# Second-layer diffusion phase regrouped into four-tile quads, with its semaphores, scratch layout and the hand-over to the Chebyshev loop reworked

A Trainium2 kernel in raw Bass, reviewed for correctness before it was run.

## The reference

~~~python
import numpy as np
import jax
import jax.numpy as jnp
def _softmax(x, axis=-1):
    return jax.nn.softmax(x, axis=axis)
def _gelu(x):
    return jax.nn.gelu(x, approximate=True)
def _silu(x):
    return jax.nn.silu(x)
def _sigmoid(x):
    return jax.nn.sigmoid(x)
def _layernorm(x, axis=-1, eps=1e-05):
    m = jnp.mean(x, axis=axis, keepdims=True)
    v = jnp.var(x, axis=axis, keepdims=True)
    return (x - m) / jnp.sqrt(v + eps)
def _scatter_add(tgt, idx, src, axis=0):
    return tgt.at[idx].add(src)
def _segment_sum(src, seg, n):
    return jax.ops.segment_sum(src, seg, n)
kernel_name = 'mk_adj_resnorm_d4_adj_r2_6883af'
def setup_inputs(seed: int=0):
    np.random.seed(seed)
    _w = jnp.asarray
    def _rec_inputs():
        import jax
        import jax.numpy as jnp
        _gk = jax.random.key(seed)
        x = -0.000929 + 1 * jax.random.normal(jax.random.fold_in(_gk, 1), (4096, 128), jnp.float32)
        _a = jax.random.bernoulli(jax.random.fold_in(_gk, 2), 0.00195312, (4096, 4096))
        _af = _a.astype(jnp.float32)
        adj = _af
        return (x, adj)
    x, adj = _rec_inputs()
    def _L0_gnn_setup():
        import jax, jax.numpy as jnp
        import numpy as np
        N, EMB, HID = (4096, 128, 128)
        key = jax.random.key(seed)
        k1, k2, k3, k4, k5, k6, k7, k8 = jax.random.split(key, 8)
        inlayer = jax.random.normal(k1, (N, EMB), dtype=jnp.float32)
        inlayer2 = jax.random.normal(k2, (N, 2 * EMB), dtype=jnp.float32)
        adj_mat = jax.random.randint(k3, (N, N), 0, 2).astype(jnp.float32)
        W1 = jax.random.normal(k4, (HID, 2 * EMB), dtype=jnp.float32) / np.sqrt(2 * EMB)
        w2 = jax.random.normal(k5, (HID,), dtype=jnp.float32) / np.sqrt(HID)
        b2 = jax.random.normal(k6, (), dtype=jnp.float32) * 0.01
        w3 = jax.random.normal(k7, (HID,), dtype=jnp.float32) / np.sqrt(HID)
        b3 = jax.random.normal(k8, (), dtype=jnp.float32) * 0.01
        return {'inlayer': inlayer, 'inlayer2': inlayer2, 'adj_mat': adj_mat, 'W1': W1, 'w2': w2, 'b2': b2, 'w3': w3, 'b3': b3}
    _L0_gnn_all = _L0_gnn_setup()
    _L0_gnn_in = {k: v for k, v in _L0_gnn_all.items() if k in ('inlayer2', 'W1', 'w2', 'b2', 'w3', 'b3')}
    del _L0_gnn_all
    def _L1_gnn_setup():
        import jax, jax.numpy as jnp
        import numpy as np
        N = 4096
        H = 128
        key = jax.random.key(seed)
        k_x, k_A, k_W = jax.random.split(key, 3)
        x = jax.random.normal(k_x, (N, H), dtype=jnp.float32)
        A = jax.random.uniform(k_A, (N, N), dtype=jnp.float32)
        alpha = jnp.array([0.5], dtype=jnp.float32)
        bound = 1.0 / np.sqrt(H)
        W = jax.random.uniform(k_W, (H, H), dtype=jnp.float32, minval=-bound, maxval=bound)
        b = jnp.zeros((H,), dtype=jnp.float32)
        t = jnp.zeros((1,), dtype=jnp.float32)
        return {'t': t, 'x': x, 'A': A, 'alpha': alpha, 'W': W, 'b': b}
    _L1_gnn_all = _L1_gnn_setup()
    _L1_gnn_in = {k: v for k, v in _L1_gnn_all.items() if k in ('t', 'alpha', 'W', 'b')}
    del _L1_gnn_all
    def _L2_gnn_setup():
        import jax, jax.numpy as jnp
        import numpy as np
        K = 5
        TAU = 0.5
        N = 4096
        IN_DIM = 128
        OUT_DIM = 128
        def _cheb_coeff(k_order: int, tau: float) -> jnp.ndarray:
            ks = jnp.arange(k_order, dtype=jnp.float32)
            x_k = jnp.cos(jnp.pi * (ks + 0.5) / k_order)
            return 2.0 / k_order * jnp.exp(-tau * x_k)
        key = jax.random.key(seed)
        k1, k2, k3 = jax.random.split(key, 3)
        x = jax.random.normal(k1, (N, IN_DIM), dtype=jnp.float32)
        laplacian = jax.random.normal(k2, (N, N), dtype=jnp.float32) / np.sqrt(N)
        limit = np.sqrt(6.0 / (IN_DIM + OUT_DIM))
        theta = jax.random.uniform(k3, (K, IN_DIM, OUT_DIM), dtype=jnp.float32, minval=-limit, maxval=limit)
        return {'x': x, 'laplacian': laplacian, 'theta': theta}
    _L2_gnn_all = _L2_gnn_setup()
    _L2_gnn_in = {k: v for k, v in _L2_gnn_all.items() if k in ('theta',)}
    del _L2_gnn_all
    def _L3_gnn_setup():
        import jax, jax.numpy as jnp
        import numpy as np
        N = 8192
        D = 128
        key = jax.random.key(seed)
        k1, k2 = jax.random.split(key)
        features = jax.random.normal(k1, (N, D), dtype=jnp.float32)
        adj = jax.random.uniform(k2, (N, N), dtype=jnp.float32)
        return {'features': features, 'adj': adj}
    _L3_gnn_all = _L3_gnn_setup()
    _L3_gnn_in = {k: v for k, v in _L3_gnn_all.items() if k in ()}
    del _L3_gnn_all
    return {'x': x, 'adj': adj, 'L0_gnn_inlayer2': _L0_gnn_in['inlayer2'], 'L0_gnn_W1': _L0_gnn_in['W1'], 'L0_gnn_w2': _L0_gnn_in['w2'], 'L0_gnn_b2': _L0_gnn_in['b2'], 'L0_gnn_w3': _L0_gnn_in['w3'], 'L0_gnn_b3': _L0_gnn_in['b3'], 'L1_gnn_t': _L1_gnn_in['t'], 'L1_gnn_alpha': _L1_gnn_in['alpha'], 'L1_gnn_W': _L1_gnn_in['W'], 'L1_gnn_b': _L1_gnn_in['b'], 'L2_gnn_theta': _L2_gnn_in['theta']}
def reference(x, adj, L0_gnn_inlayer2, L0_gnn_W1, L0_gnn_w2, L0_gnn_b2, L0_gnn_w3, L0_gnn_b3, L1_gnn_t, L1_gnn_alpha, L1_gnn_W, L1_gnn_b, L2_gnn_theta):
    import jax
    import jax.numpy as jnp
    def _L0_gnn_ref(inlayer, inlayer2, adj_mat, W1, w2, b2, w3, b3):
        import jax, jax.numpy as jnp
        import numpy as np
        N, EMB, HID = (4096, 128, 128)
        in_fts = jnp.einsum('ne,he->nh', inlayer2, W1)
        f1 = in_fts @ w2 + b2
        f2 = in_fts @ w3 + b3
        logits = f1[:, None] + f2[None, :]
        logits = adj_mat * logits
        bias_mat = -1000000000.0 * (1.0 - (adj_mat > 0).astype(jnp.float32))
        coefs = jax.nn.softmax(jax.nn.leaky_relu(logits, 0.01) + bias_mat, axis=1)
        vals = coefs @ inlayer
        return vals
    def _L1_gnn_ref(t, x, A, alpha, W, b):
        import jax, jax.numpy as jnp
        import numpy as np
        N = 4096
        H = 128
        a = alpha[0]
        A_prime = a * A
        diag = jnp.diagonal(A_prime) + (1.0 - a)
        A_prime = A_prime.at[jnp.arange(N), jnp.arange(N)].set(diag)
        out_degree = A_prime.sum(axis=1)
        inv_deg = jnp.where(out_degree == 0.0, 0.0, 1.0 / out_degree)
        x = inv_deg[:, None] * A_prime @ x
        x = x @ W.T + b
        return jax.nn.relu(x)
    def _L2_gnn_ref(x, laplacian, theta):
        import jax, jax.numpy as jnp
        import numpy as np
        K = 5
        TAU = 0.5
        N = 4096
        IN_DIM = 128
        OUT_DIM = 128
        def _cheb_coeff(k_order: int, tau: float) -> jnp.ndarray:
            ks = jnp.arange(k_order, dtype=jnp.float32)
            x_k = jnp.cos(jnp.pi * (ks + 0.5) / k_order)
            return 2.0 / k_order * jnp.exp(-tau * x_k)
        coeff = _cheb_coeff(K, TAU)
        tx_prev, tx_curr = (x, laplacian @ x)
        tx_list = [tx_prev, tx_curr]
        for _ in range(2, K):
            tx_next = 2.0 * (laplacian @ tx_curr) - tx_prev
            tx_list.append(tx_next)
            tx_prev, tx_curr = (tx_curr, tx_next)
        tx_stack = jnp.stack(tx_list, axis=0)
        return jnp.einsum('kni,kio,k->no', tx_stack, theta, coeff)
    def _L3_gnn_ref(features, adj):
        import jax, jax.numpy as jnp
        import numpy as np
        N = 8192
        D = 128
        return jnp.matmul(adj, features)
    x = _layernorm(x + _L0_gnn_ref(x, L0_gnn_inlayer2, adj, L0_gnn_W1, L0_gnn_w2, L0_gnn_b2, L0_gnn_w3, L0_gnn_b3), axis=-1)
    x = _layernorm(x + _L1_gnn_ref(L1_gnn_t, x, adj, L1_gnn_alpha, L1_gnn_W, L1_gnn_b), axis=-1)
    x = _layernorm(x + _L2_gnn_ref(x, adj, L2_gnn_theta), axis=-1)
    x = _layernorm(x + _L3_gnn_ref(x, adj), axis=-1)
    return x
_drawn_inputs = setup_inputs
def setup_inputs(seed=0):
    import zlib
    import numpy as np
    out = dict(_drawn_inputs(seed))
    spreads = {'L1_gnn_b': (0.0, 0.1)}
    factors = {}
    for name, (base, spread) in spreads.items():
        noise = np.random.default_rng([zlib.crc32(name.encode()), seed]).standard_normal(out[name].shape)
        drawn = base * np.exp(spread * noise) if base else spread * noise
        out[name] = jnp.asarray(drawn.astype(out[name].dtype))
    for name, factor in factors.items():
        out[name] = (out[name] * factor).astype(out[name].dtype)
    return out
~~~

## The kernel before

This version passed the check below.

Parts that the change does not touch are left out, as marked.

~~~python
from contextlib import ExitStack
import numpy as np
import concourse.bass as bass
from concourse import mybir
def gnn_kernel(nc, adj_blocks, x_nodes, in2_t, w1, w23, wt, theta, row_params, out):
    fp32 = mybir.dt.float32
    fp16 = mybir.dt.float16
    fp8 = mybir.dt.float8e4
    i32 = mybir.dt.int32
    ALU = mybir.AluOpType
    ACT = mybir.ActivationFunctionType
    AX = mybir.AxisListType
    RMAX = bass.bass_isa.ReduceOp.max
    N = 4096
    D = 128
    P = 128
    T = N // P
    ORDERS = theta.shape[1]
    EPS = 1e-5
    SLOPE = 0.01
    TAU = 0.5
    COEFF = [2.0 / ORDERS * float(np.exp(-TAU * np.cos(np.pi * (k + 0.5) / ORDERS))) for k in range(ORDERS)]
    EXPONENT_BITS = 0x7F800000
    PART_TOP = 2.0 ** 15
    TINY = 1e-30
    PAIRS = 8
    LOGIT_LIMIT = 32.0
    LOW_LIMIT = 4000.0
    SPAN = 1024
    SPANS = N // SPAN
    SPAN_TILES = SPAN // P
    LOAD_TILES = 2
    LOADS = SPANS * T // LOAD_TILES
    LOADS_PER_SPAN = T // LOAD_TILES
    SLOTS = 4
    ADJ_SEMS = 8
    DX = D + 1
    PER_BANK = 3
    SPAN_BANKS = -(-SPAN_TILES // PER_BANK)
    QUAD = 4
    QUADS = T // QUAD
    WIDE = QUAD * D
    GW = 2 * D + 1
    with ExitStack() as ctx:
        def sb(name, shape, dt=fp32):
            return ctx.enter_context(nc.sbuf_tensor(name, shape, dt))
        def sem(name):
            return ctx.enter_context(nc.semaphore(name))
        adj8 = sb("adj8", [P, T * N], fp8)
        adj3 = adj8[:, :].rearrange("p (t n) -> p t n", t=T)
        in2 = adj8[:, (T - 8) * N:].bitcast(fp32).rearrange("p (e n) -> p e n", e=2)
        xh = sb("xh", [P, T * DX])
        x3 = xh[:, :].rearrange("p (t d) -> p t d", t=T)
        h2t = xh[:, 0:N]
        h = sb("h", [P, N])
        h3d = h[:, :].rearrange("p (t d) -> p t d", t=T)
        work = sb("work", [P, 8208])
        expo = work[:, 0:SLOTS * SPAN].rearrange("p (s n) -> p s n", s=SLOTS)
        weight = work[:, SLOTS * SPAN:2 * SLOTS * SPAN].rearrange("p (s n) -> p s n", s=SLOTS)
        gparts = work[:, 0:T * GW // 2].bitcast(fp16).rearrange("p (t w) -> p t w", t=T)
        g_own = work[:, 4112:4112 + N].rearrange("p (t d) -> p t d", t=T)
        parts = [work[:, base:base + N].bitcast(fp16).rearrange("p (m q w) -> p m q w", m=QUADS, q=2)
                 for base in (0, 4112)]
        tmp = sb("tmp", [P, 1536])
        xr = tmp[:, 0:SPAN_TILES * D].rearrange("p (t d) -> p t d", t=SPAN_TILES)
        mix = tmp[:, 1024:1024 + D]
        v_cols = tmp[:, 0:4]
        v1_wide = tmp[:, 512:512 + 2 * P].rearrange("p (e n) -> p e n", e=2)
        w2_wide = tmp[:, 1024:1024 + P]
        squares = tmp[:, 0:(ORDERS + 1) * D]
        w1_sb = sb("w1_sb", [P, 2 * P])
        w23_sb = sb("w23_sb", [P, 2])
        wt_sb = sb("wt_sb", [P, D])
        th = sb("th", [P, ORDERS * D])
        th_scaled = sb("th_scaled", [P, (ORDERS - 1) * D])
        rows = sb("rows", [P, 3 + D])
        b2_col, b3_col, alpha_col, bias_row = rows[:, 0:1], rows[:, 1:2], rows[:, 2:3], rows[:, 3:3 + D]
        ident = sb("ident", [P, P])
        ones = sb("ones", [P, P])
        xsum = sb("xsum", [P, D])
        f1_cols = sb("f1_cols", [P, T])
        f2_cols = sb("f2_cols", [P, T])
        q_cols = sb("q_cols", [P, T])
        low_cols = sb("low_cols", [P, T])
        eps_col = sb("eps_col", [P, 1])
        isolated = sb("isolated", [P, SPAN_TILES])
        denom = sb("denom", [P, SPAN_TILES])
        inv_denom = sb("inv_denom", [P, SPAN_TILES])
        stats = sb("stats", [P, 6 * 2])
        mv = sb("mv", [P, 2 * SPAN_TILES])
        mv3 = mv[:, :].rearrange("p (t k) -> p t k", k=2)
        std = sb("std", [P, SPAN_TILES])
        rstd = sb("rstd", [P, SPAN_TILES])
        deg = sb("deg", [P, T])
        limits = sb("limits", [P, 8])
        flag = sb("flag", [P, 1], i32)
        lift_cols = sb("lift_cols", [P, T])
        stage = work[:, 0:2 * LOAD_TILES * SPAN].rearrange("p (s t n) -> p s t n", s=2, t=LOAD_TILES)
        diag = work[:, 4096:4096 + SPAN].rearrange("p (t n) -> p t n", t=SPAN_TILES)
        run_max = work[:, 4096:4096 + SPAN]
        row_max = work[:, 5120:5120 + SPAN]
        exp_up, exp_low = run_max, row_max
        careful_weight = work[:, 6144:6144 + SPAN]
        up_row = work[:, 7168:7168 + SPAN]
        small = sb("small", [P, 16])
        scales = sb("scales", [P, 16])
        S_G, INV_SG, ONE_MINUS_A, S4, GROW, INV_GROW = [scales[:, n:n + 1] for n in range(6)]
        OWN = scales[:, 13:14]
        EV, SUB, EV0, SUB0 = [scales[:, n:n + 1] for n in range(6, 10)]
        S_K = {4: S4, 3: scales[:, 10:11], 2: scales[:, 11:12], 1: scales[:, 12:13]}
        bank = [ctx.enter_context(nc.psum_tensor(f"bank{n}", [P, WIDE], fp32)) for n in range(8)]
# ... lines 112 to 164 left out
        diff_done = sem("diff_done")
        diff_low = sem("diff_low")
        diff_read = sem("diff_read")
        var1_ready = sem("var1_ready")
        std1_ready = sem("std1_ready")
        h2_ready = sem("h2_ready")
        h2t_done = sem("h2t_done")
        h2t_copied = sem("h2t_copied")
# ... lines 173 to 180 left out
        var2_ready = sem("var2_ready")
        std2_ready = sem("std2_ready")
        out_ready = sem("out_ready")
        block = ctx.enter_context(nc.Block())
        def adj_target(load):
            c, j = load // LOADS_PER_SPAN, load % LOADS_PER_SPAN * LOAD_TILES
            return adj3[:, j:j + LOAD_TILES, c * SPAN:(c + 1) * SPAN]
        def wait_adj(eng, load):
            eng.wait_ge(adj_in[load % ADJ_SEMS], 16 * (load // ADJ_SEMS + 1))
        def att_acc(c, t, cols=slice(0, DX)):
            b = SPAN_BANKS * (c % 2) + t // PER_BANK
            base = t % PER_BANK * DX
            return bank[b][:, base + cols.start:base + cols.stop]
        LIMITS_AT = 24
        STD_AT = 20
        def turned_slot(c):
            return h[:, c % 2 * WIDE:(c % 2 + 1) * WIDE]
        def out_slot(c):
            return h[:, (2 + c % 2) * WIDE:(3 + c % 2) * WIDE]
        old_b = h[:, 4 * WIDE:5 * WIDE]
        new_b = h[:, 5 * WIDE:6 * WIDE]
        @block.sync
        def _(sp):
            for e in range(2):
                sp.dma_start(in2[:, e, :], in2_t[:, e, :]).then_inc(in2_in[e], 16)
            sp.dma_start(x3[:, :, 0:D], x_nodes).then_inc(x_in, 16)
            def load_residual(c):
                if c >= 1:
                    sp.wait_ge(h1_ready, SPAN_TILES * c)
                else:
                    sp.wait_ge(norms_done, 1)
                sp.dma_start(xr, x_nodes[:, c * SPAN_TILES:(c + 1) * SPAN_TILES, :]).then_inc(xr_in, 16)
# ... lines 213 to 215 left out
            with sp.If(sp.value_load(flag[0:1, 0:1], min_val=0, max_val=1)):
                sp.wait_ge(h1_ready, T)
                for c in range(SPANS):
# ... lines 219 to 221 left out
                    for sweep in range(2):
# ... lines 223 to 225 left out
                        with sp.Fori(0, PAIRS) as pair:
                            for s in range(2):
                                source = sp.snap(pair * 2 + s)
                                if sweep == 0:
                                    sp.wait_ge(careful_used[s], c * PAIRS + pair + 1)
                                else:
                                    sp.wait_ge(careful_ready, c * T + pair * 2 * LOAD_TILES + 1)
                                sp.dma_start(stage[:, s, :, :], adj_blocks[c, source, :, :, :])\
# ... lines 234 to 239 left out
            for s in range(2):
                sp.wait_ge(out_stored[s], 16 * QUADS // 2)
        @block.gpsimd
        def _(pool):
            nc.gpsimd.memset(ones[:, :], 1.0).then_inc(const_ready, 1)
            nc.gpsimd.memset(eps_col[:, :], EPS).then_inc(const_ready, 1)
            nc.gpsimd.memset(ident[:, :], 0.0).then_inc(const_ready, 1)
            pool.wait_ge(const_ready, 3)
            nc.gpsimd.affine_select(out=ident[:, :], in_=ident[:, :], compare_op=ALU.not_equal, fill=1.0,
                                    base=0, pattern=[[-1, P]], channel_multiplier=1).then_inc(const_ready, 1)
            nc.gpsimd.memset(x3[:, :, D:DX], 1.0).then_inc(const_ready, 1)
            for load in range(LOADS):
                if load == LOADS_PER_SPAN - 4:
                    pool.wait_ge(f1_row_done, QUADS)
                if load >= ADJ_SEMS:
                    wait_adj(pool, load - ADJ_SEMS)
# ... lines 256 to 266 left out
            pool.wait_ge(deg_max, 1)
            nc.gpsimd.partition_all_reduce(small[:, 9:10], small[:, 8:9], P, RMAX).then_inc(pool_reduced, 1)
        @block.scalar
        def _(act):
# ... lines 271 to 273 left out
            act.wait_ge(v_done, 1)
            nc.scalar.copy(v_cols, bank[6][:, 0:4]).then_inc(v_ready, 1)
            act.wait_ge(v_done, 2)
            nc.scalar.copy(v1_wide, bank[7][:, 0:2 * P].rearrange("p (e n) -> p e n", e=2)).then_inc(v_ready, 1)
            act.wait_ge(weights_in[2], 16)
            for c in range(QUADS):
                act.wait_ge(f1_row_done, c + 1)
                nc.scalar.activation(h[:, c * WIDE:(c + 1) * WIDE], bank[c % 4][:, :], ACT.Identity,
                                     bias=b2_col).then_inc(f1_row_ready, 1)
            act.wait_ge(part_scale_var, 1)
            nc.scalar.activation(small[:, 4:6], small[:, 2:4], ACT.Sqrt).then_inc(part_scale_root, 1)
            act.wait_ge(f_cols_ready, 1)
            act.wait_ge(f_cols_ready, 2)
            nc.scalar.activation(q_cols[:, :], f2_cols[:, :], ACT.Exp, scale=SLOPE).then_inc(q_ready, 1)
            act.wait_ge(f1_row_ready, QUADS)
            for c in range(SPANS):
                for j in range(T):
# ... lines 291 to 293 left out
                    nc.scalar.activation(expo[:, n % SLOTS, :], h[:, c * SPAN:(c + 1) * SPAN], ACT.Exp,
                                         bias=f2_cols[:, j:j + 1], scale=1.0 - SLOPE).then_inc(expo_ready, 1)
                    if c >= 1 and j == STD_AT:
                        act.wait_ge(var_ready, c)
                        nc.scalar.activation(std[:, :], mv3[:, :, 1], ACT.Sqrt, bias=eps_col[:, :])\
                            .then_inc(std_ready, 1)
            act.wait_ge(var_ready, SPANS)
            nc.scalar.activation(std[:, :], mv3[:, :, 1], ACT.Sqrt, bias=eps_col[:, :]).then_inc(std_ready, 1)
            act.wait_ge(flag_ready, 1)
            with act.If(act.value_load(flag[0:1, 0:1], min_val=0, max_val=1)):
                for c in range(SPANS):
                    act.wait_ge(rows_ready, c + 1)
                    with act.Fori(0, T) as j:
                        act.wait_ge(careful_ready, c * T + j + 1)
                        nc.scalar.activation(exp_up, up_row, ACT.Exp, bias=f2_cols[:, bass.ds(j, 1)])
                        nc.scalar.activation(exp_low, h[:, bass.ds(c * SPAN, SPAN)], ACT.Exp,
                                             bias=low_cols[:, bass.ds(j, 1)]).then_inc(exps_ready, 1)
                    act.wait_ge(careful_var, c + 1)
                    nc.scalar.activation(std[:, :], mv3[:, :, 1], ACT.Sqrt, bias=eps_col[:, :])\
                        .then_inc(careful_std, 1)
            for m in range(QUADS):
                act.wait_ge(turn_done, m + 1)
                if m >= 2:
                    act.wait_ge(g_done, m - 1)
                nc.scalar.copy(tmp[:, m % 2 * WIDE:(m % 2 + 1) * WIDE], bank[m % 2][:, :])\
                    .then_inc(turn_copied, 1)
                act.wait_ge(g_done, m + 1)
                nc.scalar.mul(g_own[:, m * QUAD:(m + 1) * QUAD, :], bank[4 + m % 2][:, :]
                              .rearrange("p (t d) -> p t d", t=QUAD), OWN).then_inc(g_copied, 1)
            for t in range(T + 3):
                if t < T:
                    act.wait_ge(diff_done, t + 1)
                    if t >= 2:
                        act.wait_ge(diff_read, t - 1)
                    nc.scalar.copy(tmp[:, t % 2 * DX:(t % 2 + 1) * DX], bank[t % 4][:, D:GW]).then_inc(diff_low, 1)
                if 1 <= t <= T:
                    act.wait_ge(var1_ready, t)
                    nc.scalar.activation(std[:, (t - 1) % 2:(t - 1) % 2 + 1], mv3[:, (t - 1) % 2, 1:2], ACT.Sqrt,
                                         bias=eps_col[:, :]).then_inc(std1_ready, 1)
                if t >= 6 and t % QUAD == 2:
                    m = t // QUAD - 1
                    act.wait_ge(h2t_done, m + 1)
                    nc.scalar.copy(h2t[:, m * WIDE:(m + 1) * WIDE], bank[4 + m % 2][:, :]).then_inc(h2t_copied, 1)
            act.wait_ge(theta_ready, 1)
            for q in range(ORDERS):
                k = ORDERS - 2 - q
                for c in range(QUADS):
                    n = q * QUADS + c
                    act.wait_ge(acc_done, n + 1)
                    if n >= 2:
                        act.wait_ge(back_done, n - 1)
                    scale = EV if k >= 1 else EV0 if k == 0 else 1.0
                    nc.scalar.mul(turned_slot(n), bank[n % 2][:, :], scale).then_inc(acc_copied, 1)
                    if k <= 0:
                        r = (q - ORDERS + 2) * QUADS + c
                        act.wait_ge(var2_ready, r + 1)
                        nc.scalar.activation(std[:, 0:QUAD], mv3[:, 0:QUAD, 1], ACT.Sqrt, bias=eps_col[:, :])\
                            .then_inc(std2_ready, 1)
        @block.vector
        def _(dve):
            steps = [0]
            def step(ins):
                steps[0] += 1
                ins.then_inc(dve_step, 1)
                dve.wait_ge(dve_step, steps[0])
            tt, ts, stt = nc.vector.tensor_tensor, nc.vector.tensor_scalar, nc.vector.scalar_tensor_tensor
            dve.wait_ge(const_ready, 5)
            dve.wait_ge(weights_in[1], 16)
            ts(w2_wide, ones[:, :], w23_sb[:, 0:1], None, ALU.mult).then_inc(w2_wide_ready, 1)
            dve.wait_ge(weights_in[2], 16)
            dve.wait_ge(f_cols_done, 1)
            f_psum = bank[6][:, 64:64 + 2 * T].rearrange("p (t k) -> p t k", k=2)
            ts(f1_cols[:, :], f_psum[:, :, 0], b2_col, None, ALU.add).then_inc(f_cols_ready, 1)
            ts(f2_cols[:, :], f_psum[:, :, 1], b3_col, None, ALU.add).then_inc(f_cols_ready, 1)
            dve.wait_ge(f_cols_ready, 2)
            step(nc.vector.reduce_max(limits[:, 0:1], f1_cols[:, :], AX.X))
# ... lines 370 to 378 left out
            dve.wait_ge(weights_in[4], 16)
            dve.wait_ge(f1_row_done, QUADS)
            dve.wait_ge(v_ready, 2)
            step(tt(squares[:, 0:D], wt_sb[:, :], wt_sb[:, :], ALU.mult))
            for k in range(ORDERS):
                step(ts(th[:, k * D:(k + 1) * D], th[:, k * D:(k + 1) * D], COEFF[k], None, ALU.mult))
            tt(squares[:, D:], th[:, :], th[:, :], ALU.mult).then_inc(squares_ready, 1)
            dve.wait_ge(norms_done, 1)
            step(nc.vector.reduce_max(small[:, 0:1], bank[5][:, 0:D], AX.X))
# ... lines 388 to 390 left out
            step(ts(small[:, 0:2], small[:, 0:2], D / PART_TOP ** 2, TINY, ALU.mult, ALU.max))
            nc.vector.reciprocal(small[:, 2:4], small[:, 0:2]).then_inc(part_scale_var, 1)
            dve.wait_ge(part_scale_root, 1)
            step(ts(small[:, 10:12].bitcast(i32), small[:, 4:6].bitcast(i32), EXPONENT_BITS, None, ALU.bitwise_and))
# ... lines 395 to 425 left out
            def att_norm(c, t):
                ts(h3d[:, c * SPAN_TILES + t, :], xr[:, t, :], mv3[:, t, 0:1], rstd[:, t:t + 1],
                   ALU.subtract, ALU.mult).then_inc(h1_ready, 1)
            dve.wait_ge(q_ready, 1)
            for c in range(SPANS):
                for j in range(T):
# ... lines 432 to 437 left out
                    stt(weight[:, n % SLOTS, :], expo[:, n % SLOTS, :], q_cols[:, j:j + 1],
                        adj3[:, j, c * SPAN:(c + 1) * SPAN], ALU.max, ALU.mult).then_inc(weight_ready, 1)
                    if c >= 1:
                        if j == 3:
# ... lines 442 to 449 left out
            dve.wait_ge(limits_reduced, 1)
            ts(flag[:, :], limits[:, 4:5], LOGIT_LIMIT, None, ALU.is_gt).then_inc(flag_ready, 1)
            dve.wait_ge(weight_used, SPANS * T)
            att_scalars(SPANS - 1)
# ... lines 454 to 459 left out
            with dve.If(dve.value_load(flag[0:1, 0:1], min_val=0, max_val=1)):
# ... lines 461 to 471 left out
                MAX_STEPS, WEIGH_STEPS = PAIRS * 2 * (LOAD_TILES - 1), T
                CHUNK_STEPS = SPAN_TILES - 1 + 2 + MAX_STEPS + 5 + WEIGH_STEPS + 2 * SPAN_BANKS + 1 \
                    + 4 * SPAN_TILES - 1 + 1
                for c in range(SPANS):
# ... lines 476 to 510 left out
                    cstep(tt(up_row, f1_row, row_max, ALU.subtract))
                    stt(f1_row, f1_row, SLOPE, row_max, ALU.mult, ALU.subtract).then_inc(rows_ready, 1)
                    dve.wait_ge(rows_ready, c + 1)
                    weigh_base = taken[1] + taken[0]
                    with dve.Fori(0, PAIRS) as pair:
                        for s in range(2):
                            dve.wait_ge(careful_in[s], ((2 * c + 1) * PAIRS + pair + 1) * 16)
                            for u in range(LOAD_TILES):
                                k = s * LOAD_TILES + u
                                dve.wait_ge(exps_ready, c * T + pair * 2 * LOAD_TILES + k + 1)
                                tt(exp_up, exp_up, exp_low, ALU.max).then_inc(careful_step, 1)
                                dve.wait_ge(careful_step, weigh_base + pair * 2 * LOAD_TILES + k + 1)
                                dve.wait_ge(careful_multiplied, c * T + pair * 2 * LOAD_TILES + k + 1)
# ... lines 524 to 529 left out
                    for t in range(SPAN_TILES):
                        cstep(stt(mix, xsum[:, :], isolated[:, t:t + 1], att_acc(0, t, slice(0, D)), ALU.mult, ALU.add))
                        cstep(stt(xr[:, t, :], mix, inv_denom[:, t:t + 1], xr[:, t, :], ALU.mult, ALU.add))
                        cstep(nc.vector.bn_stats(stats[:, 0:6], xr[:, t, :]))
                        one = nc.vector.bn_aggr(mv3[:, t, :], stats[:, 0:6])
                        if t < SPAN_TILES - 1:
                            cstep(one)
                    one.then_inc(careful_var, 1)
                    dve.wait_ge(careful_var, c + 1)
                    dve.wait_ge(careful_std, c + 1)
                    cstep(nc.vector.reciprocal(rstd[:, :], std[:, :]))
                    for t in range(SPAN_TILES):
                        one = ts(h3d[:, bass.ds(c * SPAN_TILES + t, 1), :], xr[:, t:t + 1, :], mv3[:, t, 0:1],
                                 rstd[:, t:t + 1], ALU.subtract, ALU.mult)
                    one.then_inc(careful_done, 1)
                    assert taken[0] == CHUNK_STEPS, taken[0]
            step(nc.vector.memset(gparts[:, :, 2 * D:GW], 1.0))
            for m in range(QUADS):
                quad = slice(m * QUAD, (m + 1) * QUAD)
                dve.wait_ge(g_copied, m + 1)
                g_psum = bank[4 + m % 2][:, :].rearrange("p (t d) -> p t d", t=QUAD)
                step(ts(gparts[:, quad, 0:D], g_psum, S_G, None, ALU.mult))
                stt(gparts[:, quad, D:2 * D], g_psum, S_G, gparts[:, quad, 0:D], ALU.mult, ALU.subtract)\
                    .then_inc(g_low_ready, 1)
            def layer_norm(rows_in, k, ready):
                for t in range(k):
                    step(nc.vector.bn_stats(stats[:, 0:6], rows_in(t)))
                    last = nc.vector.bn_aggr(mv3[:, t, :], stats[:, 0:6])
                    if t < k - 1:
                        step(last)
                last.then_inc(ready, 1)
            def diff_slot(t):
                return tmp[:, 512 + t % 2 * D:512 + (t % 2 + 1) * D]
            def diff_tile(t):
                p = bank[t % 4]
                low = tmp[:, t % 2 * DX:(t % 2 + 1) * DX]
                dve.wait_ge(diff_low, t + 1)
                step(nc.vector.tensor_copy(deg[:, t:t + 1], low[:, D:DX]))
                step(ts(small[:, 0:1], deg[:, t:t + 1], alpha_col, ONE_MINUS_A, ALU.mult, ALU.add))
                step(ts(small[:, 1:2], small[:, 0:1], 0.0, None, ALU.is_equal))
                step(tt(small[:, 2:3], small[:, 0:1], small[:, 1:2], ALU.add))
                step(nc.vector.reciprocal(small[:, 3:4], small[:, 2:3]))
                step(ts(small[:, 4:5], small[:, 1:2], -1.0, 1.0, ALU.mult, ALU.add))
                step(stt(small[:, 5:6], small[:, 3:4], small[:, 4:5], INV_SG, ALU.mult, ALU.mult))
                s = diff_slot(t)
                tt(s, p[:, 0:D], low[:, 0:D], ALU.add).then_inc(diff_read, 1)
                dve.wait_ge(diff_read, t + 1)
                step(stt(s, s, alpha_col, g_own[:, t, :], ALU.mult, ALU.add))
                step(stt(s, s, small[:, 5:6], bias_row, ALU.mult, ALU.add))
                step(stt(s, s, 0.0, h3d[:, t, :], ALU.max, ALU.add))
                step(nc.vector.bn_stats(stats[:, 0:6], s))
                nc.vector.bn_aggr(mv3[:, t % 2, :], stats[:, 0:6]).then_inc(var1_ready, 1)
                dve.wait_ge(var1_ready, t + 1)
            def diff_norm(t):
                dve.wait_ge(std1_ready, t + 1)
                step(nc.vector.reciprocal(rstd[:, 0:1], std[:, t % 2:t % 2 + 1]))
                ts(h3d[:, t, :], diff_slot(t), mv3[:, t % 2, 0:1], rstd[:, 0:1], ALU.subtract, ALU.mult)\
                    .then_inc(h2_ready, 1)
                dve.wait_ge(h2_ready, t + 1)
            def b4_parts(m):
                dve.wait_ge(b4_done, m + 1)
                step(nc.vector.tensor_copy(parts[1][:, m, 0, :], bank[6 + m % 2][:, :]))
                tt(parts[1][:, m, 1, :], bank[6 + m % 2][:, :], parts[1][:, m, 0, :], ALU.subtract)\
                    .then_inc(parts_ready, 1)
            for t in range(T):
                diff_tile(t)
                if t >= 1:
                    diff_norm(t - 1)
                if t >= 7 and t % QUAD == 3:
                    b4_parts((t - 7) // QUAD)
            diff_norm(T - 1)
            nc.vector.reduce_max(small[:, 8:9], deg[:, :], AX.X).then_inc(deg_max, 1)
            dve.wait_ge(pool_reduced, 1)
            step(ts(small[:, 10:11], small[:, 9:10], 4.0, 4.0, ALU.mult, ALU.add))
            step(ts(GROW.bitcast(i32), small[:, 10:11].bitcast(i32), EXPONENT_BITS, None, ALU.bitwise_and))
            step(nc.vector.reciprocal(INV_GROW, GROW))
            for k in (3, 2, 1):
                step(tt(S_K[k], S_K[k + 1], INV_GROW, ALU.mult))
            step(ts(EV, INV_GROW, 2.0, None, ALU.mult))
            step(stt(SUB, INV_GROW, -1.0, INV_GROW, ALU.mult, ALU.mult))
            step(nc.vector.reciprocal(EV0, S_K[1]))
            step(nc.vector.reciprocal(SUB0, S_K[2]))
            step(ts(SUB0, SUB0, -1.0, None, ALU.mult))
            for k in (3, 2, 1):
                step(ts(th_scaled[:, (3 - k) * D:(4 - k) * D], th[:, k * D:(k + 1) * D], S_K[k + 1], 0.5,
                        ALU.mult, ALU.mult))
            step(tt(th[:, 0:D], th[:, 0:D], ident[:, :], ALU.add))
            ts(th_scaled[:, 3 * D:4 * D], th[:, 0:D], S_K[1], None, ALU.mult).then_inc(theta_ready, 1)
            b4_parts(QUADS - 1)
            for q in range(ORDERS):
                k = ORDERS - 2 - q
                dst = parts[q % 2]
                for c in range(QUADS):
                    n = q * QUADS + c
                    back = bank[2 + n % 2][:, :]
                    if k >= 0 and k <= 2:
                        step(tt(old_b, dst[:, c, 0, :], dst[:, c, 1, :], ALU.add))
                    if k < 0:
                        step(tt(old_b, parts[1][:, c, 0, :], parts[1][:, c, 1, :], ALU.add))
                    dve.wait_ge(back_done, n + 1)
                    if k == 3:
                        nc.vector.tensor_copy(new_b, back).then_inc(back_read, 1)
                    else:
                        minus = SUB if k >= 1 else SUB0 if k == 0 else 1.0
                        stt(new_b, old_b, minus, back, ALU.mult, ALU.add).then_inc(back_read, 1)
                    dve.wait_ge(back_read, n + 1)
                    if k <= 0:
                        layer_norm(lambda t: new_b[:, t * D:(t + 1) * D], QUAD, var2_ready)
                        r = (q - ORDERS + 2) * QUADS + c
                        dve.wait_ge(std2_ready, r + 1)
                        step(nc.vector.reciprocal(rstd[:, 0:QUAD], std[:, 0:QUAD]))
                        if k < 0 and c >= 2:
                            dve.wait_ge(out_stored[c % 2], 16 * (c // 2))
                        dst_rows = new_b if k == 0 else out_slot(c)
                        for t in range(QUAD):
                            one = ts(dst_rows[:, t * D:(t + 1) * D], new_b[:, t * D:(t + 1) * D], mv3[:, t, 0:1],
                                     rstd[:, t:t + 1], ALU.subtract, ALU.mult)
                            if k == 0 or t < QUAD - 1:
                                step(one)
# ... lines 649 to 651 left out
                    step(nc.vector.tensor_copy(dst[:, c, 0, :], new_b))
                    tt(dst[:, c, 1, :], new_b, dst[:, c, 0, :], ALU.subtract).then_inc(parts_ready, 1)
                    dve.wait_ge(parts_ready, (q + 1) * QUADS + c + 1)
        @block.tensor
        def _(pe):
# ... lines 657 to 689 left out
            last.then_inc(xsum_done, 1)
            pe.wait_ge(f1_row_ready, QUADS)
            pe.wait_ge(part_scale_var, 1)
            UNROLL = SLOTS
# ... lines 694 to 710 left out
            with pe.If(pe.value_load(flag[0:1, 0:1], min_val=0, max_val=1)):
                for c in range(SPANS):
# ... lines 713 to 717 left out
                    for j0, count in ((0, 1), (1, T - 1)):
                        with pe.Fori(j0, j0 + count) as j:
                            pe.wait_ge(careful_ready, c * T + j + 2)
                            for t in range(SPAN_TILES):
                                last = mm(att_acc(0, t), careful_weight[:, t * P:(t + 1) * P],
                                          x3[:, bass.ds(j, 1), :].rearrange("p a d -> p (a d)"),
                                          start=(j0 == 0 and t % PER_BANK == 0), stop=False, skip_group_check=True)
                            last.then_inc(careful_multiplied, 1)
                pe.wait_ge(careful_done, SPANS)
            def turn(m, b):
                for t in range(QUAD):
                    last = nc.tensor.transpose(bank[b][:, t * D:(t + 1) * D], h3d[:, m * QUAD + t, :], ident[:, :])
                return last
            def project(m):
                pe.wait_ge(turn_copied, m + 1)
                if m >= 2:
                    pe.wait_ge(g_low_ready, m - 1)
                for t in range(QUAD):
                    o = m % 2 * WIDE + t * P
                    last = mm(bank[4 + m % 2][:, t * D:(t + 1) * D], tmp[:, o:o + P], wt_sb[:, :], start=True, stop=True)
                last.then_inc(g_done, 1)
            pe.wait_ge(h1_ready, T)
            for m in range(QUADS):
                if m >= 2:
                    pe.wait_ge(turn_copied, m - 1)
                turn(m, m % 2).then_inc(turn_done, 1)
                if m >= 1:
                    project(m - 1)
            project(QUADS - 1)
            def turn_h2(m):
                pe.wait_ge(h2_ready, (m + 1) * QUAD)
                if m >= 2:
                    pe.wait_ge(h2t_copied, m - 1)
                turn(m, 4 + m % 2).then_inc(h2t_done, 1)
            def start_b4(m):
                pe.wait_ge(h2t_copied, m + 1)
                if m >= 2:
                    pe.wait_ge(parts_ready, m - 1)
                for t in range(QUAD):
                    o = (m * QUAD + t) * P
                    last = mm(bank[6 + m % 2][:, t * D:(t + 1) * D], h2t[:, o:o + P], th[:, (ORDERS - 1) * D:],
                              start=True, stop=True)
                last.then_inc(b4_done, 1)
            for t in range(T):
                if t >= 4:
                    pe.wait_ge(diff_read, t - 3)
                for j in range(T):
                    if t == 0 and j % QUAD == 0:
                        pe.wait_ge(g_low_ready, j // QUAD + 1)
                    last = mm(bank[t % 4][:, 0:GW], adj3[:, j, t * P:(t + 1) * P], gparts[:, j, :],
                              start=(j == 0), stop=(j == T - 1))
                last.then_inc(diff_done, 1)
                if t >= 5 and t % QUAD == 1:
                    turn_h2(t // QUAD - 1)
                if t >= 6 and t % QUAD == 2:
                    start_b4(t // QUAD - 1)
            turn_h2(QUADS - 1)
            start_b4(QUADS - 1)
            def turn_back(n):
                pe.wait_ge(acc_copied, n + 1)
                if n >= 2:
                    pe.wait_ge(back_read, n - 1)
                for t in range(QUAD):
                    last = nc.tensor.transpose(bank[2 + n % 2][:, t * D:(t + 1) * D],
                                               turned_slot(n)[:, t * P:(t + 1) * P], ident[:, :])
                last.then_inc(back_done, 1)
            pe.wait_ge(diff_read, T)
            for q in range(ORDERS):
                src = parts[(q + 1) % 2]
                plain = q == ORDERS - 1
                for c in range(QUADS):
                    n = q * QUADS + c
                    if n >= 2:
                        pe.wait_ge(acc_copied, n - 1)
                    for j in range(T):
                        if c == 0 and j % QUAD == 0:
                            pe.wait_ge(parts_ready, q * QUADS + j // QUAD + 1)
                        for part in range(2):
                            last = mm(bank[n % 2][:, :], src[:, j // QUAD, part, j % QUAD * P:(j % QUAD + 1) * P],
                                      adj3[:, j, c * WIDE:(c + 1) * WIDE], start=(j == 0 and part == 0),
                                      stop=(plain and j == T - 1 and part == 1))
                        if j == 3 and c >= 1:
                            turn_back(n - 1)
                    if not plain:
                        if n == 0:
                            pe.wait_ge(theta_ready, 1)
                        last = mm(bank[n % 2][:, :], th_scaled[:, q * D:(q + 1) * D], h2t[:, c * WIDE:(c + 1) * WIDE],
                                  start=False, stop=True)
                    last.then_inc(acc_done, 1)
                turn_back(q * QUADS + QUADS - 1)
_SHAPES = dict(n=4096, tiles=32, p=128, spans=4, loads=16, pair=2, span=1024)
def kernel(x, adj, L0_gnn_inlayer2, L0_gnn_W1, L0_gnn_w2, L0_gnn_b2, L0_gnn_w3, L0_gnn_b3, L1_gnn_t, L1_gnn_alpha,
# ... lines 810 to 817 left out
    blocks = adj.T.reshape(s["loads"], s["pair"], s["p"], s["spans"], s["span"]).transpose(3, 0, 2, 1, 4)
    nodes = host(x).reshape(s["tiles"], s["p"], -1).transpose(1, 0, 2)
    in2_t = host(L0_gnn_inlayer2).T.reshape(2, s["p"], s["n"]).transpose(1, 0, 2)
    row = _np.concatenate([host(L0_gnn_b2).reshape(1), host(L0_gnn_b3).reshape(1), host(L1_gnn_alpha).reshape(1),
# ... lines 822 to 834 left out
    args = [nc.dram_tensor(k, v.shape, _mybir.dt.from_np(v.dtype), kind="ExternalInput").ap() for k, v in arrays.items()]
    out = nc.dram_tensor("out", (s["n"], s["p"]), _mybir.dt.float32, kind="ExternalOutput").ap()
# ... lines 837 to 839 left out
~~~

## The change

The diffusion layer (adjacency times projected features, degree scaling, ReLU, residual, layer norm) issued a long chain of tiny Vector instructions for each 128-row tile, each followed by a wait. The change leaves only the PSUM evacuation per tile. Degree inversion, scaling, residual, statistics and normalisation now run once per quad of four tiles, so there are fewer instructions and waits. The last transpose and the last `start_b4` move inside the first Chebyshev accumulation, and PE waits only for the bank it needs, so PE stays busy across the phase boundary.

~~~diff
--- before.py
+++ after.py
@@ -85,9 +85,11 @@
         eps_col = sb("eps_col", [P, 1])
         isolated = sb("isolated", [P, SPAN_TILES])
         denom = sb("denom", [P, SPAN_TILES])
         inv_denom = sb("inv_denom", [P, SPAN_TILES])
-        stats = sb("stats", [P, 6 * 2])
+        stats = sb("stats", [P, 6 * QUAD])
+        inv_deg = sb("inv_deg", [P, QUAD])
+        no_deg = sb("no_deg", [P, QUAD])
         mv = sb("mv", [P, 2 * SPAN_TILES])
         mv3 = mv[:, :].rearrange("p (t k) -> p t k", k=2)
         std = sb("std", [P, SPAN_TILES])
         rstd = sb("rstd", [P, SPAN_TILES])
@@ -192,8 +194,10 @@
             base = t % PER_BANK * DX
             return bank[b][:, base + cols.start:base + cols.stop]
         LIMITS_AT = 24
         STD_AT = 20
+        def low_slot(t):
+            return tmp[:, t % QUAD * DX:(t % QUAD + 1) * DX]
         def turned_slot(c):
             return h[:, c % 2 * WIDE:(c % 2 + 1) * WIDE]
         def out_slot(c):
             return h[:, (2 + c % 2) * WIDE:(3 + c % 2) * WIDE]
@@ -319,18 +323,18 @@
                     .then_inc(turn_copied, 1)
                 act.wait_ge(g_done, m + 1)
                 nc.scalar.mul(g_own[:, m * QUAD:(m + 1) * QUAD, :], bank[4 + m % 2][:, :]
                               .rearrange("p (t d) -> p t d", t=QUAD), OWN).then_inc(g_copied, 1)
-            for t in range(T + 3):
+            for t in range(T + 4):
                 if t < T:
                     act.wait_ge(diff_done, t + 1)
-                    if t >= 2:
-                        act.wait_ge(diff_read, t - 1)
-                    nc.scalar.copy(tmp[:, t % 2 * DX:(t % 2 + 1) * DX], bank[t % 4][:, D:GW]).then_inc(diff_low, 1)
-                if 1 <= t <= T:
-                    act.wait_ge(var1_ready, t)
-                    nc.scalar.activation(std[:, (t - 1) % 2:(t - 1) % 2 + 1], mv3[:, (t - 1) % 2, 1:2], ACT.Sqrt,
-                                         bias=eps_col[:, :]).then_inc(std1_ready, 1)
+                    if t >= 4:
+                        act.wait_ge(diff_read, t - 3)
+                    nc.scalar.copy(low_slot(t), bank[t % 4][:, D:GW]).then_inc(diff_low, 1)
+                if t >= QUAD and t % QUAD == 0:
+                    act.wait_ge(var1_ready, t // QUAD)
+                    nc.scalar.activation(std[:, 0:QUAD], mv3[:, 0:QUAD, 1], ACT.Sqrt, bias=eps_col[:, :])\
+                        .then_inc(std1_ready, 1)
                 if t >= 6 and t % QUAD == 2:
                     m = t // QUAD - 1
                     act.wait_ge(h2t_done, m + 1)
                     nc.scalar.copy(h2t[:, m * WIDE:(m + 1) * WIDE], bank[4 + m % 2][:, :]).then_inc(h2t_copied, 1)
@@ -557,48 +561,62 @@
                     last = nc.vector.bn_aggr(mv3[:, t, :], stats[:, 0:6])
                     if t < k - 1:
                         step(last)
                 last.then_inc(ready, 1)
-            def diff_slot(t):
-                return tmp[:, 512 + t % 2 * D:512 + (t % 2 + 1) * D]
-            def diff_tile(t):
-                p = bank[t % 4]
-                low = tmp[:, t % 2 * DX:(t % 2 + 1) * DX]
+            def diff_quad(m):
+                return tmp[:, 520 + m % 2 * 504:520 + m % 2 * 504 + WIDE]
+            def diff_add(t):
+                low = low_slot(t)
                 dve.wait_ge(diff_low, t + 1)
-                step(nc.vector.tensor_copy(deg[:, t:t + 1], low[:, D:DX]))
-                step(ts(small[:, 0:1], deg[:, t:t + 1], alpha_col, ONE_MINUS_A, ALU.mult, ALU.add))
-                step(ts(small[:, 1:2], small[:, 0:1], 0.0, None, ALU.is_equal))
-                step(tt(small[:, 2:3], small[:, 0:1], small[:, 1:2], ALU.add))
-                step(nc.vector.reciprocal(small[:, 3:4], small[:, 2:3]))
-                step(ts(small[:, 4:5], small[:, 1:2], -1.0, 1.0, ALU.mult, ALU.add))
-                step(stt(small[:, 5:6], small[:, 3:4], small[:, 4:5], INV_SG, ALU.mult, ALU.mult))
-                s = diff_slot(t)
-                tt(s, p[:, 0:D], low[:, 0:D], ALU.add).then_inc(diff_read, 1)
-                dve.wait_ge(diff_read, t + 1)
-                step(stt(s, s, alpha_col, g_own[:, t, :], ALU.mult, ALU.add))
-                step(stt(s, s, small[:, 5:6], bias_row, ALU.mult, ALU.add))
-                step(stt(s, s, 0.0, h3d[:, t, :], ALU.max, ALU.add))
-                step(nc.vector.bn_stats(stats[:, 0:6], s))
-                nc.vector.bn_aggr(mv3[:, t % 2, :], stats[:, 0:6]).then_inc(var1_ready, 1)
-                dve.wait_ge(var1_ready, t + 1)
-            def diff_norm(t):
-                dve.wait_ge(std1_ready, t + 1)
-                step(nc.vector.reciprocal(rstd[:, 0:1], std[:, t % 2:t % 2 + 1]))
-                ts(h3d[:, t, :], diff_slot(t), mv3[:, t % 2, 0:1], rstd[:, 0:1], ALU.subtract, ALU.mult)\
-                    .then_inc(h2_ready, 1)
-                dve.wait_ge(h2_ready, t + 1)
+                nc.vector.tensor_copy(deg[:, t:t + 1], low[:, D:DX])
+                o = t % QUAD * D
+                tt(diff_quad(t // QUAD)[:, o:o + D], bank[t % 4][:, 0:D], low[:, 0:D], ALU.add).then_inc(diff_read, 1)
+            def diff_finish(m):
+                s, tiles = diff_quad(m), range(m * QUAD, (m + 1) * QUAD)
+                dve.wait_ge(diff_read, (m + 1) * QUAD)
+                step(ts(inv_deg[:, :], deg[:, m * QUAD:(m + 1) * QUAD], alpha_col, ONE_MINUS_A, ALU.mult, ALU.add))
+                step(ts(no_deg[:, :], inv_deg[:, :], 0.0, None, ALU.is_equal))
+                step(tt(inv_deg[:, :], inv_deg[:, :], no_deg[:, :], ALU.add))
+                step(nc.vector.reciprocal(inv_deg[:, :], inv_deg[:, :]))
+                step(ts(no_deg[:, :], no_deg[:, :], -1.0, 1.0, ALU.mult, ALU.add))
+                step(stt(inv_deg[:, :], inv_deg[:, :], INV_SG, no_deg[:, :], ALU.mult, ALU.mult))
+                own = g_own[:, m * QUAD:(m + 1) * QUAD, :].rearrange("p t d -> p (t d)")
+                step(stt(s, s, alpha_col, own, ALU.mult, ALU.add))
+                for u in range(QUAD):
+                    last = stt(s[:, u * D:(u + 1) * D], s[:, u * D:(u + 1) * D], inv_deg[:, u:u + 1], bias_row,
+                               ALU.mult, ALU.add)
+                step(last)
+                step(stt(s, s, 0.0, h[:, m * WIDE:(m + 1) * WIDE], ALU.max, ALU.add))
+                for u in range(QUAD):
+                    last = nc.vector.bn_stats(stats[:, 6 * u:6 * u + 6], s[:, u * D:(u + 1) * D])
+                step(last)
+                for u in range(QUAD):
+                    last = nc.vector.bn_aggr(mv3[:, u, :], stats[:, 6 * u:6 * u + 6])
+                last.then_inc(var1_ready, 1)
+            def diff_norm(m):
+                dve.wait_ge(std1_ready, m + 1)
+                step(nc.vector.reciprocal(rstd[:, 0:QUAD], std[:, 0:QUAD]))
+                for u in range(QUAD):
+                    last = ts(h3d[:, m * QUAD + u, :], diff_quad(m)[:, u * D:(u + 1) * D], mv3[:, u, 0:1],
+                              rstd[:, u:u + 1], ALU.subtract, ALU.mult)
+                last.then_inc(h2_ready, 1)
+                dve.wait_ge(h2_ready, m + 1)
             def b4_parts(m):
                 dve.wait_ge(b4_done, m + 1)
                 step(nc.vector.tensor_copy(parts[1][:, m, 0, :], bank[6 + m % 2][:, :]))
                 tt(parts[1][:, m, 1, :], bank[6 + m % 2][:, :], parts[1][:, m, 0, :], ALU.subtract)\
                     .then_inc(parts_ready, 1)
             for t in range(T):
-                diff_tile(t)
-                if t >= 1:
-                    diff_norm(t - 1)
-                if t >= 7 and t % QUAD == 3:
-                    b4_parts((t - 7) // QUAD)
-            diff_norm(T - 1)
+                diff_add(t)
+                if t >= QUAD and t % QUAD == 0:
+                    diff_norm(t // QUAD - 1)
+                if t % QUAD == QUAD - 1:
+                    diff_finish(t // QUAD)
+                    if t >= 2 * QUAD:
+                        b4_parts(t // QUAD - 2)
+            b4_parts(QUADS - 2)
+            diff_norm(QUADS - 1)
+            b4_parts(QUADS - 1)
             nc.vector.reduce_max(small[:, 8:9], deg[:, :], AX.X).then_inc(deg_max, 1)
             dve.wait_ge(pool_reduced, 1)
             step(ts(small[:, 10:11], small[:, 9:10], 4.0, 4.0, ALU.mult, ALU.add))
             step(ts(GROW.bitcast(i32), small[:, 10:11].bitcast(i32), EXPONENT_BITS, None, ALU.bitwise_and))
@@ -614,9 +632,8 @@
                 step(ts(th_scaled[:, (3 - k) * D:(4 - k) * D], th[:, k * D:(k + 1) * D], S_K[k + 1], 0.5,
                         ALU.mult, ALU.mult))
             step(tt(th[:, 0:D], th[:, 0:D], ident[:, :], ALU.add))
             ts(th_scaled[:, 3 * D:4 * D], th[:, 0:D], S_K[1], None, ALU.mult).then_inc(theta_ready, 1)
-            b4_parts(QUADS - 1)
             for q in range(ORDERS):
                 k = ORDERS - 2 - q
                 dst = parts[q % 2]
                 for c in range(QUADS):
@@ -744,9 +761,9 @@
                 if m >= 1:
                     project(m - 1)
             project(QUADS - 1)
             def turn_h2(m):
-                pe.wait_ge(h2_ready, (m + 1) * QUAD)
+                pe.wait_ge(h2_ready, m + 1)
                 if m >= 2:
                     pe.wait_ge(h2t_copied, m - 1)
                 turn(m, 4 + m % 2).then_inc(h2t_done, 1)
             def start_b4(m):
@@ -766,31 +783,34 @@
                         pe.wait_ge(g_low_ready, j // QUAD + 1)
                     last = mm(bank[t % 4][:, 0:GW], adj3[:, j, t * P:(t + 1) * P], gparts[:, j, :],
                               start=(j == 0), stop=(j == T - 1))
                 last.then_inc(diff_done, 1)
-                if t >= 5 and t % QUAD == 1:
+                if t >= 6 and t % QUAD == 2:
                     turn_h2(t // QUAD - 1)
-                if t >= 6 and t % QUAD == 2:
+                if t >= 7 and t % QUAD == 3:
                     start_b4(t // QUAD - 1)
-            turn_h2(QUADS - 1)
-            start_b4(QUADS - 1)
             def turn_back(n):
                 pe.wait_ge(acc_copied, n + 1)
                 if n >= 2:
                     pe.wait_ge(back_read, n - 1)
                 for t in range(QUAD):
                     last = nc.tensor.transpose(bank[2 + n % 2][:, t * D:(t + 1) * D],
                                                turned_slot(n)[:, t * P:(t + 1) * P], ident[:, :])
                 last.then_inc(back_done, 1)
-            pe.wait_ge(diff_read, T)
             for q in range(ORDERS):
                 src = parts[(q + 1) % 2]
                 plain = q == ORDERS - 1
                 for c in range(QUADS):
                     n = q * QUADS + c
-                    if n >= 2:
+                    if n < 2:
+                        pe.wait_ge(diff_read, T - QUAD + 1 + n)
+                    else:
                         pe.wait_ge(acc_copied, n - 1)
                     for j in range(T):
+                        if n == 0 and j == T - 3 * QUAD:
+                            turn_h2(QUADS - 1)
+                        if n == 0 and j == T - 2 * QUAD:
+                            start_b4(QUADS - 1)
                         if c == 0 and j % QUAD == 0:
                             pe.wait_ge(parts_ready, q * QUADS + j // QUAD + 1)
                         for part in range(2):
                             last = mm(bank[n % 2][:, :], src[:, j // QUAD, part, j % QUAD * P:(j % QUAD + 1) * P],
~~~

## The check

The check is the build for the chip, then a run in the instruction-level simulator with its race detector on. The run must end, and the outputs must be finite and agree with the reference within bounds. The ways it can end:

A. it passes
B. a data race: two accesses to the same memory (SBUF, PSUM or DRAM) that nothing orders, a PSUM bank conflict among them
C. a semaphore race: a wait that different increments can meet, or an increment or clear that is not ordered with a wait and can change what the wait sees
D. deadlock or hang: instructions wait on each other for ever, whether the build finds the cycle, the simulator stops, or the run times out
E. NaN or inf turns up in an output or on the way
F. wrong values: finite, but they differ from the reference by more than the check allows
G. a read of memory that was never written or still holds another tile's data, or an access out of bounds
H. the build refuses the kernel: no space, an operand or instruction that the hardware rules do not allow, or a check of the builder such as low-precision accumulation
I. the chip stops the program with an error

## The review, before the run

**Scratch in `tmp` (1536 columns), the riskiest place.** `low_slot(t)` covers columns 0 to 515. `diff_quad(m)` is `tmp[:, 520 + m % 2 * 504:520 + m % 2 * 504 + WIDE]` with WIDE = 512. Even quads take [520, 1032) and odd quads take [1024, 1536). The stride of 504 is smaller than the width, so columns 1024 to 1031 belong to both.

The order on DVE decides whether this matters. At t = 4 the loop runs `diff_add(t)` first and `diff_norm(t // QUAD - 1)` second.
- `diff_add(4)` writes `diff_quad(1)[:, 0:128]`, which is columns 1024 to 1151.
- `diff_norm(0)` then reads tile u = 3 at columns 904 to 1031.
- Features 120 to 127 of tile 3 have therefore been replaced by features 0 to 7 of tile 4. The same happens to tiles 11, 19 and 27.
- Odd to even is safe: `diff_add(8)` writes 520 to 647, and `diff_add(11)` comes after `diff_norm(1)`.

This is not a race. The overwritten columns were last read by `bn_stats`, which is stepped. The new write is followed by the stepped `reciprocal` on the same in-order engine before the `ts` reads. The order is fixed and wrong.

**Size of the damage.** The intruding value is the raw PSUM sum, still multiplied by `S_G` and before `inv_deg` with its `INV_SG`.
- W rows have norm near 0.6, so `S_G` is about 2^15 / (11.3 × 0.65), rounded down to 4096.
- With about 8 neighbours, the raw sums are several thousand.
- `diff_norm` multiplies them by an `rstd` near 1, so eight entries of h2 are in the thousands where a layer norm allows at most about 11.
- The theta scale is presumably applied in omitted lines so that a true layer-norm row gives |b4| ≤ 2^15. S4·theta entries are then around 100 to 200, so b4 in those rows is of order 10^6.
- `b4_parts` copies that into fp16 `parts[1]`, whose maximum is 65504. It becomes inf and the low part becomes -inf. Matmuls against an adjacency of zeros and ones turn these into NaN.
- If the cast saturated instead, the outcome would be finite wrong values.

**Semaphore counts.** `var1_ready`, `std1_ready` and `h2_ready` each reach 8. ACT's range of T + 4 reaches t = 32 (last sqrt) and t = 34 (last h2t copy). `turn_h2` waits `m + 1`, which matches.

**Deadlock.** `turn_h2(7)` sits at j = 20 and needs `diff_norm(7)`, which follows `b4_parts(6)`, which needs `b4_done` 7 from PE t = 31. `start_b4(7)` at j = 24 precedes the wait for `parts_ready` 8 at j = 28. There is no cycle.

**PSUM.**
- Banks 0 and 1 are guarded by `diff_read` 29 and 30, and tiles 28 and 29 were their last users.
- Banks 2 and 3 are covered through `theta_ready`, then `acc_copied`.
- Banks 4 to 7 keep their `h2t_copied` and `parts_ready` guards.

**Low slots.** ACT reuses a slot after `diff_read` t - 3. The deg copy precedes the incrementing `tt` on the same engine, so it is covered.

**`g_own` under `parts[1]`.** `b4_parts(m)` overwrites `g_own` quad m only after `diff_finish(m)`. This is safe.

**`mv3`, `std`, `rstd`, `stats`, `inv_deg`.** Each is reused only after a step or a cross-engine round trip. `stats` at 24 columns holds four groups of six.

**Space and shapes.** The allocations total about 212.6 kB per partition. The Trainium skill's SBUF page gives about 208 KiB (212,992 bytes) usable, so they fit narrowly. The quad-wide operands are contiguous and equal in width.

**Numerics elsewhere.** The degree-inverse algebra is the same as before, now four columns wide.

Least trusted: `diff_quad`, with its 504 stride.

Chances: A 4%, B 6%, C 1%, D 2%, E 60%, F 24%, G 1%, H 2%, I 0%.

Forecast: E.

## The result

The version produced NaN or inf.

~~~text
NonfiniteError: work has 16173 nonfinite elements, 24.67803955078125%
~~~

## The repair

A later version passed the same check. Against the failing version:

~~~diff
--- before.py
+++ after.py
@@ -55,19 +55,19 @@
         h = sb("h", [P, N])
         h3d = h[:, :].rearrange("p (t d) -> p t d", t=T)
         work = sb("work", [P, 8208])
         expo = work[:, 0:SLOTS * SPAN].rearrange("p (s n) -> p s n", s=SLOTS)
         weight = work[:, SLOTS * SPAN:2 * SLOTS * SPAN].rearrange("p (s n) -> p s n", s=SLOTS)
         gparts = work[:, 0:T * GW // 2].bitcast(fp16).rearrange("p (t w) -> p t w", t=T)
         g_own = work[:, 4112:4112 + N].rearrange("p (t d) -> p t d", t=T)
         parts = [work[:, base:base + N].bitcast(fp16).rearrange("p (m q w) -> p m q w", m=QUADS, q=2)
                  for base in (0, 4112)]
-        tmp = sb("tmp", [P, 1536])
+        tmp = sb("tmp", [P, QUAD * DX + 2 * WIDE])
         xr = tmp[:, 0:SPAN_TILES * D].rearrange("p (t d) -> p t d", t=SPAN_TILES)
         mix = tmp[:, 1024:1024 + D]
         v_cols = tmp[:, 0:4]
         v1_wide = tmp[:, 512:512 + 2 * P].rearrange("p (e n) -> p e n", e=2)
         w2_wide = tmp[:, 1024:1024 + P]
         squares = tmp[:, 0:(ORDERS + 1) * D]
         w1_sb = sb("w1_sb", [P, 2 * P])
         w23_sb = sb("w23_sb", [P, 2])
         wt_sb = sb("wt_sb", [P, D])
@@ -557,19 +557,20 @@
                     .then_inc(g_low_ready, 1)
             def layer_norm(rows_in, k, ready):
                 for t in range(k):
                     step(nc.vector.bn_stats(stats[:, 0:6], rows_in(t)))
                     last = nc.vector.bn_aggr(mv3[:, t, :], stats[:, 0:6])
                     if t < k - 1:
                         step(last)
                 last.then_inc(ready, 1)
             def diff_quad(m):
-                return tmp[:, 520 + m % 2 * 504:520 + m % 2 * 504 + WIDE]
+                base = QUAD * DX + m % 2 * WIDE
+                return tmp[:, base:base + WIDE]
             def diff_add(t):
                 low = low_slot(t)
                 dve.wait_ge(diff_low, t + 1)
                 nc.vector.tensor_copy(deg[:, t:t + 1], low[:, D:DX])
                 o = t % QUAD * D
                 tt(diff_quad(t // QUAD)[:, o:o + D], bank[t % 4][:, 0:D], low[:, 0:D], ALU.add).then_inc(diff_read, 1)
             def diff_finish(m):
                 s, tiles = diff_quad(m), range(m * QUAD, (m + 1) * QUAD)
                 dve.wait_ge(diff_read, (m + 1) * QUAD)
~~~

## Which parts matter

Each of these was run through the same check:

- only the part of the repair at lines 64 to 64 (from `tmp = sb("tmp", [P, 1536])`) of the failing version: produced NaN or inf, as before
- only the part of the repair at lines 566 to 566 (from `return tmp[:, 520 + m % 2 * 504:520 + m % 2 * 504 + WIDE]`) of the failing version: was refused by the build ("IndexError: slice (Some(1028), Some(1540), None) for dimension 1 is out of range [0, 1536] for [128, 1536] /   line 356, in gnn_kernel: @block.vector /   line 610, in _: diff_add(t)")

## Why

The fault is the layout of the two quad buffers in `tmp`. The failing line is `return tmp[:, 520 + m % 2 * 504:520 + m % 2 * 504 + WIDE]`. `WIDE` is 512 but the stride is 504, so even quads hold columns 520 to 1031 and odd quads hold 1024 to 1535. Eight columns belong to both. Four low slots of `DX` = 129 columns and two quads of 512 need 1540 columns, and `tmp` had 1536.

The overlap does harm because quad m is still live when quad m + 1 begins. At t = 4 the DVE loop runs `diff_add(4)` before `diff_norm(0)`.

1. `diff_add(4)` writes the raw sum of tile 4 into columns 1024 to 1151.
2. `diff_norm(0)` then reads tile 3 at columns 904 to 1031. Its last eight features are now the raw first eight features of tile 4.
3. Mean and variance were taken earlier in `diff_finish(0)` and are correct. The `ts` therefore scales raw sums, which still carry `S_G`, by an ordinary `rstd`, and writes them to `h3d[:, 3, :]`.
4. PE transposes quad 0 and `start_b4(0)` multiplies it by theta. The last quarter of the bank, the columns of tile 3, becomes huge.
5. `b4_parts(0)`, at t = 11, copies the bank to `parts[1][:, m, 0, :]`, an fp16 view of `work`.

By the same order, tiles 11, 19 and 27 are damaged too.

The message fits this. 16173 elements at 24.678% mean an access of 65536 elements, which is 128 × 512, the size of one `parts[1][:, m, 0, :]`. One tile of four is 16384 elements, so 98.7% of one tile is nonfinite. A |b4| of order 10^6 or more, against the fp16 maximum of 65504, would make nearly all of them overflow.

No race was reported. The write and the read are on the same engine in a fixed order, with a stepped `reciprocal` between them.

The repair has two places and needs both. The new base, `QUAD * DX + m % 2 * WIDE`, puts the quads at 516 to 1027 and 1028 to 1539, clear of each other and of the low slots at 0 to 515. This is the cure. The wider `tmp`, `QUAD * DX + 2 * WIDE`, makes room for it. The runs of the parts agree. The wider tensor alone left the overlap and produced NaN or inf as before. The new base alone was refused, because the slice from 1028 to 1540 leaves the 1536 columns, at `diff_add(t)`. Nothing in the repair is unrelated, and it removes the overwriting instead of hiding its effect.

Calling `diff_norm` before `diff_add` at each quad boundary should also avoid the damage, at the cost of overlap; not run.

The evidence does not settle which instruction raised the error, which even quad it was, or whether the bad elements were inf or NaN. The lines that scale the last theta block are left out, so the size of b4 is an estimate.

## On a chip

The fault would do harm on a chip as well: the overwrite follows from the addresses and the DVE program order, so eight features of tiles 3, 11, 19 and 27 would be wrong with no error at that point. This rests on the code. Nothing shown settles whether the fp16 copy on a chip yields inf or saturates; either way the result is wrong (not run).

## The review in hindsight

The review was right in cause, mechanism and letter. The deciding step was turning the slice into numbers, "Even quads take [520, 1032) and odd quads take [1024, 1536)", and then asking which of `diff_add(4)` and `diff_norm(0)` comes first in the loop. It also saw why the fault could not be a race: the fixed order on one engine with a stepped `reciprocal` between.

The choice between E and F rested on an estimate. "The theta scale is presumably applied in omitted lines" could not be checked from the printed code, and the behaviour of the fp16 cast was left open, which is why F kept 24%. The report of nonfinite elements in `work`, at nearly one tile in four, agrees with that estimate.

The review stopped one sum short of explaining the odd stride: 4 × 129 + 2 × 512 = 1540, four columns more than `tmp` had. It had all the numbers for it, and that sum points straight at the repair.

## What to carry to other kernels

When slots are cut by hand from one scratch tensor, compare the stride with the slot width and add up all slots against the tensor's size. A stride smaller than the width is an overlap, and here it kept every slice within bounds, so the build said nothing. When the work of one group is deferred into the next, check which bytes of the old group are still to be read at the new group's first write. Here the write and the read were ordered on one engine, so there was no race to report, and only the values showed this fault.
